# A change to a kernel

A Trainium2 kernel in raw Bass for eight cores. Each change is traced through the code before it is run; then its result is given, and at the end why.

## The inputs

From the reference program:

~~~python
kernel_name = 'mk_seq_postln_d1_jaxref_1024_1f0ce2'
~~~

The reference program's inputs, by name, type and shape, before any split over the cores:

~~~text
L0_attn_x: float32 [4, 4096, 1024]
L0_attn_W_in: float32 [1024, 1024]
L0_attn_b_in: float32 [1024]
L0_attn_B_mat: float32 [1024, 16]
L0_attn_C_mat: float32 [16, 1024]
L0_attn_W_B: float32 [1024, 1024]
L0_attn_b_B: float32 [1024]
L0_attn_W_D: float32 [1024, 1024]
L0_attn_b_D: float32 [1024]
L0_attn_W_out: float32 [1024, 1024]
L0_attn_b_out: float32 [1024]
L0_attn_W_ig: float32 [1024, 16]
L0_attn_b_ig: float32 [16]
L0_attn_W_fg: float32 [1024, 16]
L0_attn_b_fg: float32 [16]
L0_attn_gamma: float32 [1024]
L0_attn_beta: float32 [1024]
L0_ffn_w1: float32 [4096, 1024]
L0_ffn_conv_w: float32 [4096, 1, 3]
L0_ffn_conv_b: float32 [4096]
L0_ffn_w2: float32 [1024, 4096]
~~~

## The kernel

This version passes the check below. Parts that the changes do not touch are left out, as marked.

~~~python
import contextlib
import numpy as np
import ml_dtypes
import concourse.bass as bass
import concourse.mybir as mybir
from concourse.bass_utils import run_bass_kernel_spmd
F32 = mybir.dt.float32
BF16 = mybir.dt.bfloat16
I16 = mybir.dt.int16
F8 = mybir.dt.float8e4
AF = mybir.ActivationFunctionType
OP = mybir.AluOpType
AX = mybir.AxisListType.X
B, T, H, S, DH = 4, 4096, 1024, 16, 4096
EXT = T // 2 + 4
EXTP = 2176
EPS = 1e-5
NT = (EXT + 127) // 128
GM = 80
AW = 256
AWM = EXT - 7 * AW
NAG = 8
SW = 4 * AWM
RS = 5
NU = 32
NPRE = 8
GW = 256
NG = (T // 2) // GW
HW = GW + 2
NP = 16
RING = 48
MXP = 4
DQP = 10
QUANT_AT = {5: 0, 6: 1, 8: 2, 9: 3, 11: 4, 12: 5, 14: 6, 15: 7}
NSTEP = NP * (NG + 2) + 3
RQW = 384
def agroup(g):
    g0 = g * AW
    g1 = EXT if g == NAG - 1 else g0 + AW
    return g0, g1 - g0
def tile_group(t):
    g = min(t // 2, NAG - 1)
    return g, t - 2 * g
def tile_rows(t):
    return min(EXT, (t + 1) * 128) - t * 128
def group_tiles(g):
    return range(2 * g, 2 * g + 2) if g < NAG - 1 else range(2 * g, NT)
def tern_at(slot):
    k = slot - 16
# ... lines 50 to 71 stand in the diff
            s.append(tern_at(slot))
    return s
STREAM = build_stream()
# ... lines 75 to 92 stand in the diff
        return nc.dram_tensor(name, shape, dt, kind="ExternalInput").ap()
    x_tm = din("x_tm", [EXT, H])
    xo_fm = din("xo_fm", [NAG * 2 * 128, SW])
    xq_fm = din("xq_fm", [NPRE * 2 * 128, SW])
    W_in = din("W_in", [H, H])
    W_D = din("W_D", [H, H])
    W_out = din("W_out", [H, H])
# ... lines 100 to 115 left out
    qmask = din("qmask", [128, NT])
# ... lines 117 to 124 left out
    root = contextlib.ExitStack()
    st_b = contextlib.ExitStack()
    st_c = contextlib.ExitStack()
    def psum(stack, name, shape):
        return stack.enter_context(nc.psum_tensor(name, shape, F32))
# ... lines 130 to 134 left out
    off = (nc.sbuf_base + 31) // 32 * 32
    for reg, size in SIZES.items():
        start[reg] = fill[reg] = off
        off += size
# ... lines 139 to 148 left out
    dqcols = at("small", "dqcols", [128, NT])
# ... lines 150 to 155 left out
    s_qmask = at("small", "s_qmask", [128, NT])
    s_qm127 = at("small", "s_qm127", [128, NT])
# ... lines 158 to 161 left out
    tacc = at("small", "tacc", [128, 2 * NU])
# ... lines 163 to 172 left out
    for reg, n in (("win", "Win"), ("wdx", "WD"), ("wout", "Wout")):
        W_hi.append(at(reg, n + "_hi", [128, 8 * H], BF16))
        W_lo.append(at(reg, n + "_lo", [128, 8 * H], BF16))
    X_hi = [at("wdx", f"X_hi{i}", [128, 8 * AWM], BF16) for i in range(2)]
    X_lo = [at("wdx", f"X_lo{i}", [128, 8 * AWM], BF16) for i in range(2)]
# ... lines 178 to 180 left out
    pB_h = at("mid", "pB_h", [128, 8 * AWM], BF16)
    pB_l = at("mid", "pB_l", [128, 8 * AWM], BF16)
    yf = [at("mid", f"yf{i}", [128, AWM]) for i in range(2)]
    CA = at("mid", "CA", [81, H], BF16)
# ... lines 185 to 191 left out
    zS = [at("z", f"zS{i}", [128, 8 * AWM]) for i in range(2)]
# ... lines 193 to 199 left out
    ps_a = psum(st_b, "ps_a", [128, 2048])
    ps_tr = psum(st_b, "ps_tr", [128, 1024])
    ps_g = [psum(st_b, f"ps_g{i}", [128, 512]) for i in range(2)]
    st_b.close()
# ... lines 204 to 210 left out
    hpre = [at("stream", f"hpre{i}", [128, 2 * HW]) for i in range(2)]
# ... lines 212 to 215 left out
    hq_b = [at("mid", "hq_b0", [128, 32 * GW], BF16), at("z", "hq_b1", [128, 32 * GW], BF16)]
    hq_i = [at("mid", f"hq_i{i}", [128, 4 * GW], I16) for i in range(2)]
    dqs = [at("mid", f"dqs{i}", [128, HW]) for i in range(2)]
    o_t = [at("ladder", f"o_t{i}", [128, H]) for i in range(2)]
    sq_t = at("ladder", "sq_t", [128, H], BF16)
    ps_m1 = [psum(st_c, f"ps_m1_{i}", [128, 1024]) for i in range(2)]
    ps_o = psum(st_c, "ps_o", [128, 1024])
# ... lines 223 to 228 stand in the diff
    st_ld = [sem(f"st_ld{i}") for i in range(RS)]
    st_free = [sem(f"st_free{i}") for i in range(RS)]
    setup_v = sem("setup_v")
    ca_hi = sem("ca_hi")
    gt_mm = sem("gt_mm")
    gt_ev = sem("gt_ev")
    gt_tr = sem("gt_tr")
# ... lines 236 to 251 left out
    attn_mm = sem("attn_mm")
    xp_ev = sem("xp_ev")
    xp_hi = sem("xp_hi")
    xp_lo = sem("xp_lo")
    y_ev = sem("y_ev")
    y_hi = sem("y_hi")
    y_lo = sem("y_lo")
    z_ev = sem("z_ev")
# ... lines 260 to 273 left out
    dq_cp = sem("dq_cp")
# ... lines 275 to 279 left out
    h_ev = sem("h_ev")
# ... lines 281 to 301 left out
    def wait_loaded(eng, *item):
        i = PLACE[item]
        eng.wait_ge(st_ld[i % RS], 16 * (i // RS + 1))
    def wait_used(eng, *item):
        i = PLACE[item]
        eng.wait_ge(st_free[i % RS], i // RS + 1)
    def buf(*item):
        return stream[PLACE[item] % RS]
    def freed(*item):
        return st_free[PLACE[item] % RS]
# ... lines 312 to 325 stand in the diff
        eng.wait_ge(lad_g, LG * NT)
        eng.wait_ge(r1_st, 16 * NT)
        eng.wait_ge(r1q_st, 16 * (NT + 1))
    def x_index(kind, g, h):
        if kind == "xq":
            return 2 + 2 * g + h
        return h if g == 0 else 16 + 2 * g + h
# ... lines 333 to 338 left out
    def sp_tern_store(sp, w, i):
        k = (w - 1) * NU + i
# ... lines 341 to 354 left out
    def sp_stage_b(sp):
        lag = RS + 2
        for n in range(len(STREAM) + lag):
# ... lines 358 to 361 left out
            if n < len(STREAM):
# ... lines 363 to 365 left out
                if kind in ("xo", "xq"):
                    r0 = (2 * a + b) * 128
                    src = (xo_fm if kind == "xo" else xq_fm)[r0:r0 + 128, :]
# ... lines 369 to 378 left out
    def sp_group_r1q(sp, g):
        a0 = g * GW
        if g >= 2:
            sp.wait_ge(m1_mm, NP * (g - 1))
# ... lines 383 to 387 left out
    def sp_stage_c(sp):
        for i in range(4):
            sp.wait_ge(tb_st[i], 16 * NU // 4)
# ... lines 391 to 399 left out
        for i in range(4):
            sp.wait_ge(tb_st[i], 16 * 2 * NU // 4)
# ... lines 402 to 406 left out
        for L in range(1, NG + 2):
            g2 = L - 2
# ... lines 409 to 415 left out
            if L + 1 < NG:
                sp_group_r1q(sp, L + 1)
# ... lines 418 to 421 left out
        for i in range(2):
            sp.wait_ge(out_st[i], 16 * NG)
    def pe_fold_b(pe, c):
        wait_loaded(pe, "bt", 0, c)
        for nh in range(2):
            mm = pe.matmul(ps_tr[0:S, nh * 512:(nh + 1) * 512], bmt[:, c * S:(c + 1) * S],
                           buf("bt", 0, c)[:, nh * 512:(nh + 1) * 512],
                           start=(c == 0), stop=(c == 7))
        mm.then_inc(freed("bt", 0, c), 1)
    def pe_fold_rest(pe):
# ... lines 432 to 436 left out
        pe_chunk(pe, 5)
# ... lines 438 to 441 left out
        for c in range(8):
            mm = pe.matmul(ps_g[1][0:S, 1:2], bmt[:, c * S:(c + 1) * S], bbc[:, c:c + 1],
                           start=(c == 0), stop=(c == 7))
        mm.then_inc(bias_mm, 1)
        for c in range(8):
            wait_loaded(pe, "it", 0, c)
            for nh in range(2):
                mm = pe.matmul(ps_tr[0:GM, nh * 512:(nh + 1) * 512],
# ... lines 450 to 452 left out
            mm.then_inc(freed("it", 0, c), 1)
            if c in (2, 5):
                pe_chunk(pe, 6 + c // 3)
# ... lines 456 to 461 left out
    def pe_gates(pe, kind, g):
        n, bank, _ = gate_item(kind, g)
        slot = g % 2 if kind == "xo" else (g + 1) % 2
        w = agroup(g)[1] if kind == "xo" else AW
        o = ps_g[bank][0:GM, 0:w]
        if n == 0:
            pe.wait_ge(wg_lo, 1)
            pe.wait_ge(bias_v, 2)
        last = n - 2 if n <= NPRE else n - 1
        if last >= 0:
            pe.wait_ge(gate_sg, 2 * (last + 1))
            pe.wait_ge(gate_u, last + 1)
        for c in range(8):
            if c % 4 == 0:
                pe.wait_ge(x_hi, x_index(kind, g, c // 4) + 1)
                wait_used(pe, kind, g, c // 4)
            sh = WG_hi[:, c * GM:(c + 1) * GM]
            slo = WG_lo[:, c * GM:(c + 1) * GM]
            mh = X_hi[slot][:, c * AWM:c * AWM + w]
            ml = X_lo[slot][:, c * AWM:c * AWM + w]
            pe.matmul(o, sh, mh, start=(c == 0), stop=False)
            pe.matmul(o, slo, mh, start=False, stop=False)
            mm = pe.matmul(o, sh, ml, start=False, stop=(c == 7))
        mm.then_inc(gate_mm, 1)
    def pe_transposes(pe, t):
        g, si = tile_group(t)
        uw = tile_rows(t)
        pe.wait_ge(z_ev, 8 * (g + 1))
        if t >= 1:
            pe.wait_ge(lad_v, LV * (t - 1) + 4)
        for m in range(8):
            c0 = m * AWM + si * 128
            tr = pe.transpose(ps_tr[0:uw, m * 128:(m + 1) * 128],
# ... lines 495 to 506 stand in the diff
                if g == 0:
                    wait_used(pe, "w", ph, k)
                if ph == 0 and k % 4 == 0:
                    pe.wait_ge(x_hi, x_index("xo", g, k // 4) + 1)
                    wait_used(pe, "xo", g, k // 4)
                elif ph > 0:
                    pe.wait_ge((xp_lo, y_lo)[ph - 1], g * 8 + k + 1)
            mh = src_h[:, k * AWM:k * AWM + w]
            ml = src_l[:, k * AWM:k * AWM + w]
            pe.matmul(od, W_hi[ph][:, wc:wc + 128], mh, start=(k == 0), stop=False)
            pe.matmul(od, W_hi[ph][:, wc:wc + 128], ml, start=False, stop=False)
            mm = pe.matmul(od, W_lo[ph][:, wc:wc + 128], mh,
                           start=False, stop=(k == 7 and ph != 1))
        if ph == 1:
            if m == 0:
                pe.wait_ge(hs_lo, g + 1)
                pe.wait_ge(ca_hi, 4)
            mm = pe.matmul(od, CA[:, m * 128:(m + 1) * 128], hsA[g % 2][:, 0:w],
                           start=False, stop=True)
        mm.then_inc(attn_mm, 1)
    def pe_stage_b(pe):
        pe_chunk(pe, 0)
        pe.wait_ge(c_early, 16 * NEARLY)
        for c in range(8):
            pe_fold_b(pe, c)
            if c in (1, 3, 5):
                pe_chunk(pe, (c + 1) // 2)
        pe.nop().then_inc(gt_mm, 1)
        pe_chunk(pe, 4)
        pe.wait_ge(c_mid, 16 * NMID)
        pe_fold_rest(pe)
# ... lines 538 to 550 stand in the diff
                          ).then_inc(fin_mm, 1)
    def pe_m2(pe, g, j):
        si, r = divmod(j, 64)
        nh, c = divmod(r, 32)
        tn = 2 * g + si
        if j < 32 and c % 4 == 0:
            pe.wait_ge(q_cast, 8 * g + c // 4 + 1)
# ... lines 558 to 561 left out
        mm = pe.matmul(ps_o[:, nh * 512:(nh + 1) * 512],
                       hq_b[g % 2][:, c * GW + si * 128:c * GW + si * 128 + 128],
                       w2q[:, c * H + nh * 512:c * H + nh * 512 + 512],
                       start=(c == 0), stop=(c == 31))
        if c == 31:
            mm.then_inc(m2_mm, 1)
    def pe_m1(pe, L, p):
# ... lines 569 to 574 stand in the diff
            pe.wait_ge(w1_ld[p // 4], 16)
# ... lines 576 to 588 stand in the diff
            o = (t - 2 * g) * 128 + c0 - 1
            mm = pe.matmul(ps_t[:, o:o + c1 - c0],
                           dqcols[:, t:t + 1].to_broadcast([128, 128]), s_idf[:, c0:c1],
# ... lines 592 to 598 stand in the diff
        pe_dq(pe, 0)
# ... lines 600 to 607 stand in the diff
                for j in range(8 * p, 8 * p + 8):
                    pe_m2(pe, g2, j)
            if p == MXP + 1 and 0 <= q < NG:
                pe.wait_ge(mx_v, 3 * q + 2)
                if q >= 1:
                    pe.wait_ge(q_v, 8 * q)
                for si in range(2):
                    mm = pe.matmul(ps_s[:, si * 128:(si + 1) * 128],
                                   acol[q % 2][:, 4 + si:5 + si].to_broadcast([128, 128]),
                                   s_idf[:], start=True, stop=True)
# ... lines 618 to 625 stand in the diff
                for si in range(2):
                    tr = pe.transpose(ps_t[:, si * 128:(si + 1) * 128],
                                      rmax[:, si * 128:(si + 1) * 128], s_idf[:])
                tr.then_inc(mx_tr, 1)
    def dve_lo_stream(v, kind, g, h):
        slot = g % 2 if kind == "xo" else (g + 1) % 2
        s_ = slice(h * SW, (h + 1) * SW)
        v.wait_ge(x_hi, x_index(kind, g, h) + 1)
        v.tensor_sub(X_lo[slot][:, s_], buf(kind, g, h)[:], X_hi[slot][:, s_]
                     ).then_inc(freed(kind, g, h), 1)
    def dve_lo_weight(v, wi, c):
        s_ = slice(c * H, (c + 1) * H)
        v.wait_ge(w_hi, wi * 8 + c + 1)
        v.tensor_sub(W_lo[wi][:, s_], buf("w", wi, c)[:, 0:H], W_hi[wi][:, s_]
                     ).then_inc(freed("w", wi, c), 1)
    def dve_u(v, kind, g):
        n, bank, st = gate_item(kind, g)
        w = agroup(g)[1] if kind == "xo" else AW
        u = gs[st][64:80, AWM:AWM + w]
        v.wait_ge(gate_sg, 2 * n + 2)
        if kind == "xq" and g >= 2:
            v.wait_ge(scan_v, scan_index("xq", g - 2) + 1)
        if kind == "xo" and g >= 1:
            v.wait_ge(scan_v, scan_index("xo", g - 1) + 1)
        v.scalar_tensor_tensor(u, ps_g[bank][0:S, 0:w], bG[0:S, :], gs[st][32:48, 0:w],
                               OP.add, OP.mult).then_inc(gate_u, 1)
    def dve_scan(v, kind, g):
        n, bank, st = gate_item(kind, g)
        k = scan_index(kind, g)
        w = agroup(g)[1] if kind == "xo" else AW
        if kind == "xq" and g == 0:
            init = 0.0
        elif kind == "xo" and g == 0:
            init = hs0[:]
        else:
            pst = 1 + (g - 1) % 2 if kind == "xq" else gate_item("xo", g - 1)[2]
            pw = AW
            init = gs[pst][0:S, pw - 1:pw]
            v.wait_ge(scan_v, k)
        v.wait_ge(gate_u, n + 1)
        if kind == "xo" and g >= 2:
            v.wait_ge(hs_lo, g - 1)
        v.tensor_tensor_scan(gs[st][0:S, 0:w], gs[st][64:80, 0:w],
                             gs[st][64:80, AWM:AWM + w], init, OP.mult, OP.add
                             ).then_inc(scan_v, 1)
    def dve_hs_lo(v, g):
        w = agroup(g)[1]
        v.wait_ge(hs_hi, 2 * g + 2)
        v.tensor_sub(hsA[g % 2][32:48, 0:w], gs[g % 2][0:S, 0:w], hsA[g % 2][0:S, 0:w]
                     ).then_inc(hs_lo, 1)
    def dve_start(v):
# ... lines 677 to 681 left out
        for h in range(2):
            dve_lo_stream(v, "xo", 0, h)
# ... lines 684 to 697 left out
        for slot in range(5):
            dve_slot(v, slot)
# ... lines 700 to 702 left out
        dve_slot(v, 5)
# ... lines 704 to 707 left out
        for slot in (6, 7):
            dve_slot(v, slot)
# ... lines 710 to 714 left out
        for i in range(NPRE):
            dve_lo_stream(v, "xq", i, 0)
            if i == 0:
                dve_u(v, "xo", 0)
            else:
                dve_u(v, "xq", i - 1)
# ... lines 721 to 724 left out
                dve_scan(v, "xq", i - 1)
        dve_u(v, "xq", NPRE - 1)
        dve_scan(v, "xq", NPRE - 1)
# ... lines 728 to 733 left out
        dve_scan(v, "xo", 0)
        for c in range(8):
            if c == 4:
                dve_hs_lo(v, 0)
            dve_lo_weight(v, 1, c)
    def dve_tile(v, slot):
        t = tile_piece(slot, 1)
        if t is not None:
# ... lines 742 to 751 left out
        t = tile_piece(slot, 2)
        if t is not None:
# ... lines 754 to 759 left out
        t = tile_piece(slot, 3)
        if t is not None:
# ... lines 762 to 766 left out
        t = tile_piece(slot, 4)
        if t is not None:
# ... lines 769 to 776 left out
        t = tile_piece(slot, 7)
        if t is not None:
# ... lines 779 to 781 left out
        t = tile_piece(slot, 8)
        if t is not None:
# ... lines 784 to 786 left out
        t = tile_piece(slot, 9)
        if t is not None:
# ... lines 789 to 794 left out
    def dve_unit(v, slot):
        u = tern_at(slot - 1)
        if u and u[0] == "t2":
            k = (u[1] - 1) * NU + u[2]
            v.wait_ge(t2_sc, k + 1)
            if k >= 2:
                v.wait_ge(t2_cast, k - 1)
# ... lines 802 to 817 stand in the diff
            v.tensor_reduce(tsum[:], tacc[:].rearrange("p (c t) -> p c t", c=2), AX, OP.add
                            ).then_inc(fin_v, 1)
        if slot == FIN_SLOT + 1:
            v.wait_ge(fin_mm, 1)
            v.tensor_scalar(s_mean[:], ps_g[1][:, 0:2], 1.0 / (H * DH), 1e-5, OP.mult,
                            OP.max).then_inc(fin_v, 1)
            v.wait_ge(fin_v, 2)
# ... lines 825 to 835 stand in the diff
            if g >= 2 and m == 0:
                v.wait_ge(tr_pe, 2 * (g - 1))
            v.tensor_scalar(zS[g % 2][:, s_], od, s_binc[:, m:m + 1], None, OP.add
# ... lines 839 to 853 stand in the diff
            v.wait_ge(attn_mm, slot + 1)
# ... lines 855 to 866 stand in the diff
        for i in range(2):
            m = 2 * p + i
            k = 2 * n + i
            h = hpre[n % 2][:, i * HW:(i + 1) * HW]
            sa = sc_a[n % 2][:, i * GW:(i + 1) * GW]
            v.wait_ge(conv_a, k + 1)
            v.scalar_tensor_tensor(sa, h[:, 0:GW], s_cw[:, m:m + 1], sa, OP.mult, OP.add
                                   ).then_inc(conv_c, 1)
        for i in range(2):
            m = 2 * p + i
            k = 2 * n + i
            h = hpre[n % 2][:, i * HW:(i + 1) * HW]
# ... lines 879 to 882 left out
    def dve_evict(v, L, p):
        n = NP * L + p
        v.wait_ge(m1_mm, n + 1)
        if p == 0:
            v.wait_ge(dq_cp, L + 1)
        if n >= 2:
            v.wait_ge(conv_a, 2 * (n - 1))
# ... lines 890 to 896 stand in the diff
        ac = acol[q % 2]
        v.wait_ge(mx_tr, q + 1)
        v.tensor_reduce(ac[:, 0:2], ps_t[:, 0:GW].rearrange("p (c t) -> p c t", c=2),
                        AX, OP.max).then_inc(mx_v, 1)
        v.wait_ge(mx_v, 3 * q + 1)
        v.reciprocal(ac[:, 2:4], ac[:, 0:2]).then_inc(cw_v, 1)
        v.wait_ge(cw_v, 2 + q)
# ... lines 904 to 906 left out
    def dve_quant(v, q, j):
# ... lines 908 to 913 left out
        v.wait_ge(conv_s, NP * q + 2 * j + 2)
# ... lines 915 to 919 left out
    def dve_max(v, L, p):
        n = NP * L + p
        v.wait_ge(h_abs, n + 1)
        c = (NP + 1) * L + p
        if p == 0:
            if L >= 1:
# ... lines 926 to 932 left out
        if p == NP - 1:
            v.wait_ge(h_max, c + 1)
            if L >= 1:
                v.wait_ge(mx_tr, L)
            v.tensor_tensor(rmax[:], rmax2[:, 0:GW], rmax2[:, GW:2 * GW], op=OP.max
                            ).then_inc(h_max, 1)
    def dve_o_half(v, tn, nh):
        g, si = divmod(tn, 2)
        s_ = slice(nh * 512, (nh + 1) * 512)
        v.wait_ge(m2_mm, 2 * tn + nh + 1)
        if nh == 0:
            v.wait_ge(r1g_ld[tn % 2], 16 * (tn // 2 + 1))
            if tn >= 2:
                v.wait_ge(o_nrm, tn - 1)
        v.scalar_tensor_tensor(o_t[tn % 2][:, s_], ps_o[:, s_], acol[g % 2][:, 6 + si:7 + si],
                               o_t[tn % 2][:, s_], OP.mult, OP.add,
# ... lines 949 to 955 stand in the diff
        v.tensor_scalar(s_cw[:, 0:96], s_convw[:, 0:96], s_mean[:, 0:1], None, OP.mult
                        ).then_inc(cw_v, 1)
        v.wait_ge(cw_v, 1)
        for i in range(NSTEP):
            L, p = divmod(i, NP)
            q = L - 1
            if p == MXP + 1 and 0 <= q < NG:
# ... lines 963 to 968 stand in the diff
                dve_conv(v, i - 1)
            if 2 <= i <= NP * NG + 1:
                dve_max(v, *divmod(i - 2, NP))
            k = (i - 4) // 4 - 2 * NP // 4
# ... lines 973 to 979 stand in the diff
        wait_loaded(a, kind, g, h)
        if kind == "xq" and g == 1:
            a.wait_ge(attn_mm, 8)
            a.wait_ge(gate_mm, 1)
        elif kind == "xq" and g >= 2:
            a.wait_ge(gate_mm, gate_item("xq", g - 2)[0] + 1)
# ... lines 986 to 992 stand in the diff
        a.activation(W_hi[wi][:, c * H:(c + 1) * H], buf("w", wi, c)[:, 0:H], AF.Copy
                     ).then_inc(w_hi, 1)
    def act_gates(a, kind, g):
        n, bank, st = gate_item(kind, g)
        w = agroup(g)[1] if kind == "xo" else AW
        a.wait_ge(gate_mm, n + 1)
        if kind == "xq" and g >= 2:
            a.wait_ge(scan_v, scan_index("xq", g - 2) + 1)
        if kind == "xo" and g >= 1:
            a.wait_ge(scan_v, scan_index("xo", g - 1))
        for r in (slice(32, 48), slice(64, 80)):
            a.activation(gs[st][r, 0:w], ps_g[bank][r, 0:w], AF.Sigmoid, bias=bG[r, :]
                         ).then_inc(gate_sg, 1)
    def act_hs_hi(a, g):
# ... lines 1007 to 1013 stand in the diff
    def act_xtm_load(a, t):
        if t >= 1:
            a.wait_ge(lad_v, LV * (t - 1) + 5)
        else:
            a.wait_ge(ca_hi, 4)
        e = tile_rows(t)
        a.dma_start(out=xtm[0:e, :], in_=x_tm[t * 128:t * 128 + e, :]).then_inc(xtm_ld, 16)
    def act_start(a):
        for dst, src in ((s_binc, b_in_cols), (bmt, B_cols), (wigt, ig_cols), (wfgt, fg_cols)):
            a.dma_start(out=dst[:], in_=src[:]).then_inc(c_early, 16)
        act_hi_stream(a, "xo", 0, 0)
        act_hi_stream(a, "xo", 0, 1)
# ... lines 1026 to 1028 left out
        a.activation(CA[0:32, :], xtm[0:32, :], AF.Copy).then_inc(ca_hi, 1)
        a.activation(CA[32:64, :], xtm[32:64, :], AF.Copy).then_inc(ca_hi, 1)
        a.activation(t_s[64:81, :].bitcast(BF16)[:, 0:H], xtm[64:81, :], AF.Copy
                     ).then_inc(ca_hi, 1)
        for slot in range(4):
# ... lines 1034 to 1037 left out
        a.activation(t_s[0:S, :], ps_tr[0:S, :], AF.Copy).then_inc(gt_ev, 1)
        for slot in range(4, 8):
# ... lines 1040 to 1042 left out
        a.activation(t_s[0:GM, :], ps_tr[0:GM, :], AF.Copy).then_inc(wgt_ev, 1)
        a.wait_ge(wgt_tr, 1)
        a.activation(WG_hi[:].rearrange("p (c t) -> p c t", c=2),
                     ps_tr[:].rearrange("p (c t) -> p c t", c=2)[:, :, 0:4 * GM], AF.Copy
                     ).then_inc(wg_hi, 1)
        for i in range(NPRE):
            act_hi_stream(a, "xq", i, 0)
            act_hi_stream(a, "xq", i, 1)
            if i == 0:
                act_gates(a, "xo", 0)
            else:
                act_gates(a, "xq", i - 1)
        act_gates(a, "xq", NPRE - 1)
        for c in range(8):
            if c == 4:
                act_hs_hi(a, 0)
            act_hi_weight(a, 1, c)
    def act_tile(a, slot):
        t = tile_piece(slot, 4)
        if t is not None and t + 1 < NT:
            act_xtm_load(a, t + 1)
        t = tile_piece(slot, 6)
        if t is not None:
            e = tile_rows(t)
            a.wait_ge(lad_g, LG * t + 6)
            if t >= 1:
                a.wait_ge(r1_st, 16 * t)
            a.activation(ab[0:e, :], t_s[0:e, :], AF.Abs, bias=lc[0:e, 4:5]
                         ).then_inc(lad_a, 1)
        t = tile_piece(slot, 8)
        if t is not None:
            e = tile_rows(t)
            a.wait_ge(lad_v, LV * t + 9)
            a.wait_ge(lad_g, LG * t + 7)
            a.activation(ab[0:e, :], t_s[0:e, :], AF.Identity, bias=lc[0:e, 5:6],
                         scale=lc[0:e, 3:4]).then_inc(lad_a, 1)
            a.wait_ge(lad_a, LA * t + 2)
            a.dma_start(out=r1_hbm[t * 128:t * 128 + e, :], in_=ab[0:e, :]
                        ).then_inc(r1_st, 16)
        t = tile_piece(slot, 10)
        if t is not None:
            e = tile_rows(t)
            a.wait_ge(lad_v, LV * t + 11)
            a.wait_ge(r1q_st, 16 * (t + 1))
            a.activation(q_b[0:e, :], q_i[0:e, :], AF.Copy).then_inc(lad_a, 1)
            a.wait_ge(lad_a, LA * (t + 1))
# ... lines 1089 to 1103 stand in the diff
        if u:
            k = (u[1] - 1) * NU + u[2]
            wait_loaded(a, *u)
            d = buf(*u)[:, 0:1024]
            if u[0] == "t1":
                a.activation(d, d, AF.Abs, accum_out=tacc[:, k:k + 1]).then_inc(freed(*u), 1)
            else:
                if k == 0:
                    a.wait_ge(fin_v, 3)
                a.activation(d, d, AF.Identity, scale=trec[:, u[1] - 1:u[1]]
# ... lines 1114 to 1127 stand in the diff
            if c >= 2:
# ... lines 1129 to 1142 stand in the diff
        a.wait_ge(h_ev, n + 1)
        if n >= 2:
            a.wait_ge(conv_s, n - 1)
        for i in range(2):
            m = 2 * p + i
            a.activation(sc_a[n % 2][:, i * GW:(i + 1) * GW],
                         hpre[n % 2][:, i * HW + 1:i * HW + 1 + GW], AF.Identity,
                         bias=s_convb[:, m:m + 1], scale=s_cw[:, 32 + m:33 + m]
                         ).then_inc(conv_a, 1)
# ... lines 1152 to 1157 stand in the diff
        a.activation(hact[:, c0:c0 + 2 * GW], sc_a[n % 2][:], AF.Silu).then_inc(conv_s, 1)
        a.wait_ge(conv_s, n + 1)
        if n >= 2:
            a.wait_ge(h_max, (NP + 1) * ((n - 2) // NP) + (n - 2) % NP + 1)
        a.activation(habs[n % 2][:], hact[:, c0:c0 + 2 * GW], AF.Abs).then_inc(h_abs, 1)
    def act_cast(a, q, j):
        J = 8 * q + j
# ... lines 1165 to 1167 left out
        a.activation(hq_b[q % 2][:, j * 1024:(j + 1) * 1024], hq_i[J % 2][:], AF.Copy
# ... lines 1169 to 1176 left out
        a.wait_ge(o_col, OC * (tn + 1))
        a.activation(o_t[tn % 2][:], o_t[tn % 2][:], AF.Identity, bias=tcl[tn % 2][:, 9:10],
                     scale=tcl[tn % 2][:, 8:9]).then_inc(o_nrm, 1)
    def act_dq(a, g):
        a.wait_ge(dq_mm, g + 1)
        if g >= 2:
            a.wait_ge(h_ev, NP * (g - 1))
# ... lines 1184 to 1197 stand in the diff
                act_silu(a, i - 1)
            if p in QUANT_AT and 0 <= q < NG:
                act_cast(a, q, QUANT_AT[p])
            tn = (i - 9) // 8 - 2 * NP // 8
            if i % 8 == 1 and 0 <= tn < 2 * NG:
                act_o_square(a, tn)
# ... lines 1204 to 1213 stand in the diff
        slot = g % 2 if kind == "xo" else (g + 1) % 2
        s_ = slice(h * SW, (h + 1) * SW)
        gp.wait_ge(x_hi, x_index(kind, g, h) + 1)
        gp.tensor_sub(X_lo[slot][:, s_], buf(kind, g, h)[:], X_hi[slot][:, s_]
                      ).then_inc(freed(kind, g, h), 1)
    def pool_tile(gp, slot):
        t = tile_piece(slot, 0)
        if t is not None:
# ... lines 1222 to 1225 left out
        t = tile_piece(slot, 2)
        if t is not None:
# ... lines 1228 to 1234 left out
        t = tile_piece(slot, 5)
        if t is not None:
# ... lines 1237 to 1248 left out
        t = tile_piece(slot, 7)
        if t is not None:
# ... lines 1251 to 1260 left out
        t = tile_piece(slot, 8)
        if t is not None:
            e, b = tile_rows(t), LG * t
            gp.wait_ge(lad_v, LV * t + 10)
            gp.tensor_tensor(lc[0:e, 10:11], lc[0:e, 9:10], lc[0:e, 3:4], op=OP.mult
                             ).then_inc(lad_g, 1)
            gp.wait_ge(lad_g, b + 11)
            gp.tensor_tensor(lc[0:e, 11:12], lc[0:e, 10:11], s_qm127[0:e, t:t + 1],
                             op=OP.mult).then_inc(lad_g, 1)
    def pool_stage_b(gp):
        for i in range(NPRE):
# ... lines 1272 to 1278 stand in the diff
                k = (u[1] - 1) * NU + u[2]
                wait_used(gp, *u)
                if k >= 4:
                    gp.wait_ge(tb_st[k % 4], 16 * (k // 4))
# ... lines 1283 to 1288 stand in the diff
            if tn >= 2:
                gp.wait_ge(o_nrm, tn - 1)
            gp.tensor_tensor(c[:, 3:4], c[:, 0:1], c[:, 1:2], op=OP.add).then_inc(o_col, 1)
            gp.wait_ge(o_col, b + 1)
            gp.tensor_scalar(c[:, 4:5], c[:, 3:4], -1.0 / H, None, OP.mult
                             ).then_inc(o_col, 1)
            gp.wait_ge(o_col, b + 2)
# ... lines 1296 to 1328 left out
    root.close()
# ... lines 1330 to 1335 left out
def make_in_maps(inputs):
# ... lines 1337 to 1394 left out
    for c in range(8):
        b, half = c // 2, c % 2
        s = half * 2048
        lo, hi = s - 2, s + 2048 + 2
        xe = np.zeros((EXT, H), f32)
        a, bb = max(0, lo), min(T, hi)
        xe[a - lo:bb - lo] = x[b, a:bb]
        qm = np.zeros((EXTP,), f32)
        qm[a - lo:bb - lo] = 1.0
        m = dict(shared)
        m["x_tm"] = xe
        m["xo_fm"] = halves(np.stack([xe[g * AW:g * AW + AWM] for g in range(NAG)]))
# ... lines 1407 to 1411 left out
        m["qmask"] = np.ascontiguousarray(qm.reshape(NT, 128).T)
        m["hsel"] = np.full((GM, 1), float(half), f32)
        in_maps.append(m)
# ... lines 1415 to 1424 left out
~~~

## The check

Each version is built for the chip and then run in the instruction-level simulator with its race detector on. The run must end, and the outputs must be finite and agree with the reference within bounds. A version can fail by a data race, a semaphore race, a deadlock, NaN or inf, wrong values, a read of memory that it has not written, or a refusal by the build. The simulator fills memory that was never written with NaN and refuses most reads of bytes that still belong to an earlier tile. The race detector takes semaphore waits and drains, with what follows from them, as order. Queue order serves between TensorE's matmuls and transposes, except in the row-tile case below; on another engine it does not order a compute instruction's write after an earlier compute instruction's read, whatever the distance. It also counts as data races, when nothing orders them, two engines on one PSUM bank and 32-partition quadrant, reads included; two matmuls from different row tiles of one tiling mode into one bank and quadrant; and two Pool instructions in which different Q7 cores both read or both write the same 16 partitions, the cores being counted from each operand's start partition. A wait on an engine's compute instruction covers its earlier compute instructions. Most reads of SBUF or PSUM bytes last written under another tensor's name are refused, padding included.

## Change 1, to the kernel above

~~~diff
--- before.py
+++ after.py
@@ -50,22 +50,38 @@
     if 0 <= k < 2 * NU:
         return "t1", 1 + k // NU, k % NU
     p, m = divmod(slot - T2_SLOT, 8)
-    k = 6 * p + m - 1
-    if p >= 0 and 1 <= m <= 6 and k < 2 * NU:
+    k = 7 * p + m - 3
+    if p >= 0 and m < 7 and 0 <= k < 2 * NU:
         return "t2", 1 + k // NU, k % NU
     return None
-T2_SLOT = 24 + 2 * NU
+T2_SLOT = 16 + 2 * NU
 FIN_SLOT = 16 + 2 * NU
+NSLOT = 24 * NAG
+TAIL = 24 * (NAG - 2)
+FS = NSLOT - 16
+def slot_chunk(slot):
+    if slot < TAIL:
+        return slot // 24, slot // 8 % 3, slot % 8
+    k = (slot - TAIL) // 8
+    return NAG - 2 + k % 2, k // 2, slot % 8
+def phase_end(g, ph):
+    if g < NAG - 2:
+        return 24 * g + 8 * (ph + 1)
+    return TAIL + 16 * ph + 8 * (g - NAG + 2) + 8
+XO_AT, GATE_AT = {}, {}
+for _g in range(1, NAG):
+    _x, _t = (24 * _g - 14, 24 * _g - 4) if _g < NAG - 1 else (TAIL + 1, TAIL + 12)
+    XO_AT[_x], XO_AT[_x + 2] = (_g, 0), (_g, 1)
+    GATE_AT[_t] = _g
 def build_stream():
     s = [("xo", 0, 0), ("xo", 0, 1)]
     s += [("w", 0, c) for c in range(8)]
     s += [("bt", 0, c) for c in range(8)] + [("it", 0, c) for c in range(8)]
     s += [("xq", i, h) for i in range(NPRE) for h in range(2)]
     s += [("w", 1, c) for c in range(8)]
-    for slot in range(8, 24 * NAG):
-        g, r = divmod(slot, 24)
-        if r in (10, 12) and g + 1 < NAG:
-            s.append(("xo", g + 1, (r - 10) // 2))
+    for slot in range(8, NSLOT):
+        if slot in XO_AT:
+            s.append(("xo",) + XO_AT[slot])
         if slot < 16:
             s.append(("w", 2, slot - 8))
         if tern_at(slot):
@@ -75,18 +91,13 @@
 PLACE = {item: i for i, item in enumerate(STREAM)}
 def unit_block(w, i):
     return ((i // 4) * 128, (i % 4) * 1024) if w == 1 else (i * 128, 0)
-TILE_SLOTS = {0: 0, 9: 1}
-def tile_piece(slot, off):
-    g, r = divmod(slot, 24)
-    if g < NAG:
-        for first, si in TILE_SLOTS.items():
-            if r - off == first and g >= 1:
-                return 2 * (g - 1) + si
-        return None
-    v = slot - 24 * NAG - off
-    return 2 * (NAG - 1) + v // 9 if v >= 0 and v % 9 == 0 and v // 9 < 3 else None
-NSLOT = 24 * NAG
-LADDER_STEPS = 30
+TILE_AT = {24 * (g + 1) + 9 * i: 2 * g + i for g in range(NAG - 2) for i in range(2)}
+TILE_AT.update({NSLOT - 8 + 9 * i: 2 * (NAG - 2) + i for i in range(NT - 2 * (NAG - 2))})
+def tile_piece(place, off):
+    return TILE_AT.get(place - off)
+def step_places(i):
+    return (FS + i,) if i < 8 else (FS + 2 * i - 8, FS + 2 * i - 7)
+LADDER_STEPS = 2 * NP
 def build_nc():
     nc = bass.Bass("TRN2", target_bir_lowering=False)
     def din(name, shape, dt=F32):
@@ -223,6 +234,10 @@
     ps_t = psum(st_c, "ps_t", [128, 512])
     ps_s = psum(st_c, "ps_s", [128, 512])
     st_c.close()
+    st_d = contextlib.ExitStack()
+    ps_below = psum(st_d, "ps_below", [128, 3072])
+    ps_ts = psum(st_d, "ps_ts", [128, 1024])
+    st_d.close()
     c_early = sem("c_early")
     c_mid = sem("c_mid")
     c_late = sem("c_late")
@@ -312,14 +327,23 @@
     def wait_slot(eng, n):
         if n < 4:
             return
-        g, r = divmod(n - 4, 24)
-        ph, m = divmod(r, 8)
+        g, ph, m = slot_chunk(n - 4 if n < FS + 2 else n - 2)
         eng.wait_ge((xp_ev, y_ev, z_ev)[ph], g * 8 + m + 1)
+    def attn_bank(slot):
+        return slot % 4 if slot < FS else slot % 2
+    def xp_bufs(g):
+        return (X_hi[0], X_lo[0]) if g == NAG - 1 else (pB_h, pB_l)
+    def y_bufs(g):
+        if g < NAG - 2:
+            return X_hi[g % 2], X_lo[g % 2]
+        return (X_hi[1], X_lo[1]) if g == NAG - 2 else (pB_h, pB_l)
+    def m1_bank(n):
+        return ps_ts if n < NP and n % 2 == 0 else ps_m1[n % 2]
     def wait_stream_done(eng):
         for item in STREAM[-RS:]:
             wait_used(eng, *item)
     def wait_attention(eng, ph):
-        eng.wait_ge(attn_mm, 24 * (NAG - 1) + 8 * (ph + 1))
+        eng.wait_ge(attn_mm, phase_end(NAG - 1, ph))
     def wait_ladder(eng):
         eng.wait_ge(lad_v, LV * NT)
         eng.wait_ge(lad_a, LA * NT)
@@ -495,12 +519,12 @@
                               zS[g % 2][:, c0:c0 + uw], s_idf[:])
         tr.then_inc(tr_pe, 1)
     def pe_chunk(pe, slot):
-        g, r = divmod(slot, 24)
-        ph, m = divmod(r, 8)
+        g, ph, m = slot_chunk(slot)
         g0, w = agroup(g)
-        od = ps_a[:, (slot % 4) * 512:(slot % 4) * 512 + w]
+        b = attn_bank(slot)
+        od = ps_a[:, b * 512:b * 512 + w]
         wait_slot(pe, slot)
-        src_h, src_l = (pB_h, pB_l) if ph == 1 else (X_hi[g % 2], X_lo[g % 2])
+        src_h, src_l = ((X_hi[g % 2], X_lo[g % 2]), xp_bufs(g), y_bufs(g))[ph]
         for k in range(8):
             wc = k * H + m * 128
             if m == 0:
@@ -538,13 +562,12 @@
         pe_gates(pe, "xo", 0)
         for i in range(NPRE):
             pe_gates(pe, "xq", i)
-        for slot in range(8, NSLOT):
+        for slot in range(8, FS):
             pe_chunk(pe, slot)
             if tile_piece(slot, 0) is not None:
                 pe_transposes(pe, tile_piece(slot, 0))
-            g, r = divmod(slot, 24)
-            if r == 20 and g + 1 < NAG:
-                pe_gates(pe, "xo", g + 1)
+            if slot in GATE_AT:
+                pe_gates(pe, "xo", GATE_AT[slot])
             if slot == FIN_SLOT:
                 pe.wait_ge(fin_v, 1)
                 pe.matmul(ps_g[1][:, 0:2], s_ones[:], tsum[:], start=True, stop=True
@@ -569,6 +592,12 @@
         n = NP * L + p
         if n >= 2:
             pe.wait_ge(h_ev, n - 1)
+        if n == 0:
+            pe.wait_ge(dq_cp, 1)
+        if n == 1:
+            pe.wait_ge(y_ev, 8 * NAG)
+        if n == NP:
+            pe.wait_ge(z_ev, 8 * NAG)
         if p == 0:
             pe.wait_ge(r1t_ld[L % 2], 128 * (L // 2 + 1))
         if L == 0 and p % 4 == 0:
@@ -576,13 +605,15 @@
         for i in range(2):
             m = 2 * p + i
             for c in range(8):
-                mm = pe.matmul(ps_m1[n % 2][:, i * 512:i * 512 + HW],
+                mm = pe.matmul(m1_bank(n)[:, i * 512:i * 512 + HW],
                                w1q[:, c * DH + m * 128:c * DH + m * 128 + 128],
                                r1qg[L % 2][:, c * RQW + 1:c * RQW + 1 + HW],
                                start=(c == 0), stop=(c == 7))
         mm.then_inc(m1_mm, 1)
     def pe_dq(pe, g):
         pe.wait_ge(lad_g, LG * (2 * g + 3))
+        if g == 1:
+            pe.wait_ge(h_ev, NP)
         if g >= 2:
             pe.wait_ge(mx_v, 3 * (g - 2) + 1)
         for t, c0, c1 in ((2 * g, 1, 128), (2 * g + 1, 0, 128), (2 * g + 2, 0, 3)):
@@ -592,7 +623,6 @@
                            start=True, stop=True)
         mm.then_inc(dq_mm, 1)
     def pe_stage_c(pe):
-        pe.wait_ge(z_ev, 8 * NAG)
         pe.wait_ge(gate_sg, 2 * (NPRE + NAG))
         pe.wait_ge(gate_u, NPRE + NAG)
         pe.wait_ge(fin_v, 2)
@@ -600,8 +630,12 @@
         for i in range(NP * (NG + 2)):
             L, p = divmod(i, NP)
             q, g2 = L - 1, L - 2
-            if tile_piece(NSLOT + i, 0) is not None:
-                pe_transposes(pe, tile_piece(NSLOT + i, 0))
+            if i < NP:
+                pe_chunk(pe, FS + i)
+            if i < LADDER_STEPS:
+                for place in step_places(i):
+                    if tile_piece(place, 0) is not None:
+                        pe_transposes(pe, tile_piece(place, 0))
             if i == 2 * NP:
                 pe.wait_ge(lad_v, LV * NT)
             if g2 >= 0:
@@ -618,8 +652,8 @@
                 mm.then_inc(s2_bc, 1)
             if L < NG:
                 pe_m1(pe, L, p)
-            if p == DQP and L + 1 < NG:
-                pe_dq(pe, L + 1)
+            if i == NP or L >= 1 and p == DQP and L + 1 < NG:
+                pe_dq(pe, 1 if i == NP else L + 1)
             if p == MXP and 0 <= q < NG:
                 pe.wait_ge(h_max, (NP + 1) * (q + 1))
                 pe.wait_ge(dq_cp, min(L, NG - 1) + 1)
@@ -802,16 +836,15 @@
             v.tensor_scalar(tk[k % 2][:], buf(*u)[:, 0:1024], 1.49, -1.49, OP.min, OP.max
                             ).then_inc(freed(*u), 1)
     def dve_beside(v, slot):
-        g, r = divmod(slot, 24)
-        if r in (11, 13) and g + 1 < NAG:
-            dve_lo_stream(v, "xo", g + 1, (r - 11) // 2)
+        if slot - 1 in XO_AT:
+            dve_lo_stream(v, "xo", *XO_AT[slot - 1])
         if 8 <= slot < 16:
             dve_lo_weight(v, 2, slot - 8)
-        if r == 22 and g + 1 < NAG:
-            dve_u(v, "xo", g + 1)
-            dve_scan(v, "xo", g + 1)
-        if r == 0 and 1 <= g < NAG:
-            dve_hs_lo(v, g)
+        if slot - 2 in GATE_AT:
+            dve_u(v, "xo", GATE_AT[slot - 2])
+            dve_scan(v, "xo", GATE_AT[slot - 2])
+        if slot - 4 in GATE_AT:
+            dve_hs_lo(v, GATE_AT[slot - 4])
         if slot == FIN_SLOT:
             for i in range(2 * NU - RS, 2 * NU):
                 wait_used(v, "t1", 1 + i // NU, i % NU)
@@ -825,11 +858,11 @@
             v.reciprocal(trec[:], s_mean[:]).then_inc(fin_v, 1)
         dve_tile(v, slot)
     def dve_slot(v, slot):
-        g, r = divmod(slot, 24)
-        ph, m = divmod(r, 8)
+        g, ph, m = slot_chunk(slot)
         g0, w = agroup(g)
         s_ = slice(m * AWM, m * AWM + w)
-        od = ps_a[:, (slot % 4) * 512:(slot % 4) * 512 + w]
+        b = attn_bank(slot)
+        od = ps_a[:, b * 512:b * 512 + w]
         c = g * 8 + m
         if ph == 0:
             v.wait_ge(attn_mm, slot + 1)
@@ -839,15 +872,16 @@
                             ).then_inc(xp_ev, 1)
             dve_unit(v, slot)
             v.wait_ge(xp_hi, c + 1)
-            v.tensor_sub(pB_l[:, s_], zS[g % 2][:, s_], pB_h[:, s_]).then_inc(xp_lo, 1)
+            hi, lo = xp_bufs(g)
+            v.tensor_sub(lo[:, s_], zS[g % 2][:, s_], hi[:, s_]).then_inc(xp_lo, 1)
             dve_beside(v, slot)
         elif ph == 1:
             dve_unit(v, slot)
             if m < 7:
                 dve_beside(v, slot)
             v.wait_ge(y_hi, c + 1)
-            v.tensor_sub(X_lo[g % 2][:, s_], yf[m % 2][:, 0:w], X_hi[g % 2][:, s_]
-                         ).then_inc(y_lo, 1)
+            hi, lo = y_bufs(g)
+            v.tensor_sub(lo[:, s_], yf[m % 2][:, 0:w], hi[:, s_]).then_inc(y_lo, 1)
             if m == 7:
                 dve_beside(v, slot)
         else:
@@ -855,12 +889,13 @@
             v.wait_ge(xp_ev, 8 * (g + 1))
             v.scalar_tensor_tensor(zS[g % 2][:, s_], od, s_boutc[:, m:m + 1],
                                    zS[g % 2][:, s_], OP.add, OP.add).then_inc(z_ev, 1)
-            dve_unit(v, slot)
-            dve_beside(v, slot)
+            if slot < FS:
+                dve_unit(v, slot)
+                dve_beside(v, slot)
     def dve_stage_b(v):
         dve_start(v)
         v.wait_ge(c_late, 16 * NLATE)
-        for slot in range(8, NSLOT):
+        for slot in range(8, FS):
             dve_slot(v, slot)
     def dve_conv(v, n):
         p = n % NP
@@ -890,7 +925,7 @@
             v.wait_ge(conv_d, 2 * (n - 1))
         v.scalar_tensor_tensor(
             hpre[n % 2][:].rearrange("p (c t) -> p c t", c=2),
-            ps_m1[n % 2][:].rearrange("p (c t) -> p c t", c=2)[:, :, 0:HW], 1.0,
+            m1_bank(n)[:].rearrange("p (c t) -> p c t", c=2)[:, :, 0:HW], 1.0,
             dqs[L % 2][:, None, :].to_broadcast([128, 2, HW]),
             OP.mult, OP.mult).then_inc(h_ev, 1)
     def dve_mx(v, q):
@@ -949,7 +984,7 @@
                                accum_out=tcl[tn % 2][:, nh:nh + 1]).then_inc(o_ev, 1)
     def dve_stage_c(v):
         wait_stream_done(v)
-        wait_attention(v, 2)
+        wait_attention(v, 1)
         v.wait_ge(t2_cast, 2 * NU)
         for i in range(4):
             v.wait_ge(tb_st[i], 16 * 2 * NU // 4)
@@ -963,6 +998,8 @@
                 dve_mx(v, q)
             if p in QUANT_AT and 0 <= q < NG:
                 dve_quant(v, q, QUANT_AT[p])
+            if i < NP:
+                dve_slot(v, FS + i)
             if i < NP * NG:
                 dve_evict(v, L, p)
             if 1 <= i <= NP * NG:
@@ -973,7 +1010,8 @@
             if i % 4 == 0 and 0 <= k < 4 * NG:
                 dve_o_half(v, k // 2, k % 2)
             if i < LADDER_STEPS:
-                dve_tile(v, NSLOT + i)
+                for place in step_places(i):
+                    dve_tile(v, place)
     def act_hi_stream(a, kind, g, h):
         slot = g % 2 if kind == "xo" else (g + 1) % 2
         s_ = slice(h * SW, (h + 1) * SW)
@@ -986,7 +1024,7 @@
         elif kind == "xo" and g == 1:
             a.wait_ge(gate_mm, gate_item("xq", 6)[0] + 1)
         elif kind == "xo" and g >= 2:
-            a.wait_ge(attn_mm, 24 * (g - 1))
+            a.wait_ge(attn_mm, phase_end(g - 2, 2))
         a.activation(X_hi[slot][:, s_], buf(kind, g, h)[:], AF.Copy).then_inc(x_hi, 1)
     def act_hi_weight(a, wi, c):
         wait_loaded(a, "w", wi, c)
@@ -1007,7 +1045,7 @@
         w = agroup(g)[1]
         a.wait_ge(scan_v, scan_index("xo", g) + 1)
         if g >= 2:
-            a.wait_ge(attn_mm, 24 * (g - 2) + 16)
+            a.wait_ge(attn_mm, phase_end(g - 2, 1))
         for r in (0, 64):
             a.activation(hsA[g % 2][r:r + S, 0:w], gs[g % 2][0:S, 0:w], AF.Copy
                          ).then_inc(hs_hi, 1)
@@ -1089,15 +1127,14 @@
             a.dma_start(out=r1q_hbm[t * 128:t * 128 + e, :], in_=q_b[0:e, :]
                         ).then_inc(r1q_st, 16)
     def act_beside(a, slot):
-        g, r = divmod(slot, 24)
-        if r in (10, 12) and g + 1 < NAG:
-            act_hi_stream(a, "xo", g + 1, (r - 10) // 2)
+        if slot in XO_AT:
+            act_hi_stream(a, "xo", *XO_AT[slot])
         if 8 <= slot < 16:
             act_hi_weight(a, 2, slot - 8)
-        if r == 21 and g + 1 < NAG:
-            act_gates(a, "xo", g + 1)
-        if r == 23 and g + 1 < NAG:
-            act_hs_hi(a, g + 1)
+        if slot - 1 in GATE_AT:
+            act_gates(a, "xo", GATE_AT[slot - 1])
+        if slot - 3 in GATE_AT:
+            act_hs_hi(a, GATE_AT[slot - 3])
         if slot == 20:
             act_xtm_load(a, 0)
         u = tern_at(slot)
@@ -1114,14 +1151,13 @@
                              ).then_inc(t2_sc, 1)
         act_tile(a, slot)
     def act_slot(a, slot):
-        g, r = divmod(slot, 24)
-        ph, m = divmod(r, 8)
+        g, ph, m = slot_chunk(slot)
         g0, w = agroup(g)
         s_ = slice(m * AWM, m * AWM + w)
         c = g * 8 + m
         if ph == 0:
             a.wait_ge(xp_ev, c + 1)
-            a.activation(pB_h[:, s_], zS[g % 2][:, s_], AF.Copy).then_inc(xp_hi, 1)
+            a.activation(xp_bufs(g)[0][:, s_], zS[g % 2][:, s_], AF.Copy).then_inc(xp_hi, 1)
         elif ph == 1:
             od = ps_a[:, (slot % 4) * 512:(slot % 4) * 512 + w]
             a.wait_ge(attn_mm, slot + 1)
@@ -1129,14 +1165,14 @@
                 a.wait_ge(y_lo, c - 1)
             a.activation(yf[m % 2][:, 0:w], od, AF.Tanh).then_inc(y_ev, 1)
             a.wait_ge(y_ev, c + 1)
-            a.activation(X_hi[g % 2][:, s_], yf[m % 2][:, 0:w], AF.Copy).then_inc(y_hi, 1)
+            a.activation(y_bufs(g)[0][:, s_], yf[m % 2][:, 0:w], AF.Copy).then_inc(y_hi, 1)
         act_beside(a, slot)
     def act_stage_b(a):
         act_start(a)
         a.wait_ge(pad_v, 1)
         a.dma_start(out=r1q_hbm[EXT:EXTP, :], in_=q_b[0:EXTP - EXT, :]
                     ).then_inc(r1q_st, 16)
-        for slot in range(8, NSLOT):
+        for slot in range(8, FS):
             act_slot(a, slot)
     def act_tap(a, n):
         p = n % NP
@@ -1152,6 +1188,8 @@
     def act_silu(a, n):
         c0 = (n % (RING // 2)) * 2 * GW
         a.wait_ge(conv_d, 2 * n + 2)
+        if n == NP:
+            wait_attention(a, 2)
         if n >= RING // 2:
             a.wait_ge(q_v, (n - RING // 2) // 2 + 1)
             a.wait_ge(h_abs, n - RING // 2 + 1)
@@ -1184,14 +1222,14 @@
         a.activation(dqs[g % 2][:], ps_t[:, 0:HW], AF.Copy).then_inc(dq_cp, 1)
     def act_stage_c(a):
         wait_stream_done(a)
-        wait_attention(a, 2)
+        wait_attention(a, 1)
         a.wait_ge(t2_cast, 2 * NU)
         a.wait_ge(cw_v, 1)
         for i in range(NSTEP):
             L, p = divmod(i, NP)
             q = L - 1
-            if i == 0:
-                act_dq(a, 0)
+            if i in (0, NP):
+                act_dq(a, i // NP)
             if i < NP * NG:
                 act_tap(a, i)
             if 1 <= i <= NP * NG:
@@ -1204,10 +1242,11 @@
             tn = (i - 10) // 8 - 2 * NP // 8
             if i % 8 == 2 and 0 <= tn < 2 * NG:
                 act_o_norm(a, tn)
-            if p == DQP + 1 and L + 1 < NG:
+            if L >= 1 and p == DQP + 1 and L + 1 < NG:
                 act_dq(a, L + 1)
             if i < LADDER_STEPS:
-                act_tile(a, NSLOT + i)
+                for place in step_places(i):
+                    act_tile(a, place)
             if i == LADDER_STEPS:
                 wait_ladder(a)
     def pool_lo_stream(gp, kind, g, h):
@@ -1272,7 +1311,7 @@
             pool_lo_stream(gp, "xq", i, 1)
         gp.wait_ge(setup_v, 5)
         gp.wait_ge(c_late, 16 * NLATE)
-        for slot in range(8, NSLOT + LADDER_STEPS):
+        for slot in range(8, FS):
             pool_tile(gp, slot)
             u = tern_at(slot - 1)
             if u and u[0] == "t2":
@@ -1283,6 +1322,9 @@
                 gp.tensor_copy(tb[k % 4][:], tk[k % 2][:], saturate=False
                                ).then_inc(t2_cast, 1)
     def pool_stage_c(gp):
+        for i in range(LADDER_STEPS):
+            for place in step_places(i):
+                pool_tile(gp, place)
         for tn in range(2 * NG):
             c, b = tcl[tn % 2], OC * tn
             gp.wait_ge(o_ev, 2 * tn + 2)
~~~

### Trace

1. The diff, in order.
- t2 units move: `T2_SLOT` 88 to 80, `k = 7 * p + m - 3`.
- `slot_chunk`/`phase_end`: groups 0–5 keep 24 slots each; groups 6 and 7 interleave by phase from `TAIL`=144. `NSLOT`=192, `FS`=176.
- `XO_AT`/`GATE_AT` hold stream and gate places.
- `TILE_AT` and `step_places` move the ladder.
- `ps_below`/`ps_ts` are a new PSUM view.
- `wait_slot`, `attn_bank`, `xp_bufs`, `y_bufs`, `m1_bank` choose banks and buffers.
- PE, DVE, ACT and Pool loops stop stage B at 176; the last 16 chunks run inside stage C.

2. Slot order. Slots 144–151 are g6 ph0, 152–159 g7 ph0, 160–167 g6 ph1, 168–175 g7 ph1, 176–183 g6 ph2, 184–191 g7 ph2. `phase_end(6,2)`=144+32+8=184 and `phase_end(7,1)`=176 agree. `phase_end(5,2)`=144.

3. Is the t2 schedule complete? k=0 needs p=0, m=3: slot 83. k=63 gives 7p+m=66: p=9, m=3, slot 155. m=7 is skipped. `dve_unit` uses slot-1 and reaches 156, below 176. FIN_SLOT is 80; `fin_v` 3 comes at slot 82 or after in DVE, while ACT waits `fin_v,3` at slot 83. Before this, DVE at 80–82 needs nothing from ACT 83 except the phase evictions of its own slots. Slots 80–82 are g=3, r=8..10, ph1. `dve_slot` for 82 waits `y_hi` of slot 82, which ACT posts earlier. It closes.

4. XO places. For g=1: `24-14`=10 and 12, gate 20, as before. For g=6: 130, 132, gate 140. For g=7: 145, 147, gate 156. `act_hi_stream` g=7 waits `attn_mm >= phase_end(5,2)`=144. X_hi[1] was last read by g5 ph2 at 136–143, and ACT at slot 145 waits for `attn_mm` 144 before that cast. PE at slot 152 waits `x_hi` with `x_index("xo",7,0)`=30, posted at ACT slot 145. DVE lows come at slots 146 and 148 and are waited by `wait_used`. Stream order: XO items are appended in slot order, and t2 units at those slots too, ACT loading xo before the unit; consistent.

5. Gates for g=7 at PE slot 156, ACT at 157, DVE u/scan at 158, hs_hi at 159, hs_lo at 160. PE consumes `hs_lo` 8 at slot 168, g=7 ph1. The sequence is feasible. `pe_gates` waits `gate_sg` and `gate_u` of the earlier gate. `act_hs_hi` g=7 waits `phase_end(5,1)`=136. For g=6: gate 140, hs_hi 143, hs_lo 144, used at PE 160. DVE at 160 ph1 runs `dve_beside` before `y_hi`. For m=7 beside comes after; none of these places depends on that.

6. `wait_slot`. For n<178 it waits chunk n-4. n=176 waits slot 172, g7 ph1 m4, `y_ev >= 61`. n=177 waits 173. n≥178 waits n-2. Banks: slot 176 uses bank 0 and follows slot 172 (172%4=0); 177 bank 1 follows 173. 178 bank 0 waits 176. In stage C banks 0 and 1 of `ps_a` alone are used. `y_ev` ordering: 60 for g7 m3 is 7*8+3+1; g6 and g7 are in sequence, so monotonic. `z_ev` for 176–191: g6 49..56, g7 57..64; monotonic.

7. Buffers. `xp_bufs(6)` is pB, `xp_bufs(7)` is X[0]. X[0] holds xo 6, read by PE slots 144–151. ACT writes X_hi[0] at slot 152 after `xp_ev` 57, which follows `attn_mm` 153. Ordered. `y_bufs(6)` is X[1], holding xo 7, read at 152–159: ACT at slot 160 waits `attn_mm 161`. `gates xo 7` also reads X[1] at PE after chunk 156, before PE 161. The DVE writes follow `y_hi`. `y_bufs(7)` is pB, read by g6 ph1, 160–167; ACT at 168 waits 169. PE's g7 ph2 reads pB at 184. `y_lo`, `xp_lo` counts g*8+k+1 are in order. pB for g6 xp at slot 144 follows g5 ph1 reads at 128–135.

8. zS: DVE slot 152 (g7) writes zS[1] `od + bias`; g5's transposes must finish: `tr_pe >= 2*(g-1)`=12, tiles 0..11. TILE_AT for g=5, t=10 and 11 is at 144 and 153. PE issues t=11 transposes after chunk 153. DVE at slot 152 m=0 waits `tr_pe` 12; PE chunk 153 does not need slot 152 of DVE, as `wait_slot(153)` waits 149. For g=6, slot 144 waits `tr_pe` 10: t=9 sits at 129. Transposes at 153 wait `lad_v >= LV*10+4`, from tile 10's DVE pieces at offsets 1 and 2, places 145 and 146, before DVE 152. But dve_tile runs in `dve_beside`, which at ph0 follows `xp_lo`; slot 146 precedes 152. Piece 1 of t=10 at DVE 145. z_ev 48 is posted in 143. It closes.

9. ACT and DVE cross waits. Does PE at slot 152 need `x_hi` 31 and DVE lows? Yes and these are at 145–148. PE slot 160 needs `xp_lo` 49 at DVE 144. No cycle. Tile 11, places 153 to 163, finishes before 176.

10. Late tiles: `TILE_AT` base 184: t=12 at 184, 13 at 193, 14 at 202, 15 at 211, 16 at 220; NT=17 since EXT=2052. `step_places`: i<8 gives 176+i; i=8 gives 184,185; i=31 gives 230,231. t=16's offset 10 is 230. All covered. Place 184 is at step 8, when PE has issued chunk 184. t=12 needs `z_ev` 56 (g6, chunk 183, DVE step 7). t=13 at step 12 (place 192,193), place 202 at i=17, t=14 needs `z_ev` 64, posted at DVE step 15.

11. PE step 12's transposes for t=13 wait `lad_v >= LV*12+4`, pieces 185 and 186 at DVE steps 8 and 9. DVE step 9 needs PE steps ≤9. Step 17's t=14: piece 2 of t=13 is place 195, DVE step 13. Step 21 (place 211) for t=15: piece at 204, step 18. Step 26 (220): 213, step 22. Fine. Pieces waiting on `lad_a` at ACT places lag similarly. DVE piece 1 of t=13 at place 194, step 13, after PE step 12. A tile's DVE piece 7 may wait on ACT piece 6 at an earlier or same step; ACT step contents rely on DVE step i for tap and silu, so a same-step pair needs inspection.

12. Places 2j and 2j+1 now share a step. ACT piece 6 of t=12 is place 190, step 11; DVE piece 7 is 191, step 11, at step end. ACT tile 6 waits `lad_g LG*t+6` from Pool piece 5, place 189. ACT step 11: tap 11 needs `h_ev` 12, DVE step 11's evict, earlier in DVE's step than its tile pieces. ACT silu 10 needs `conv_d` 22 from DVE step 11's conv 10, needing `conv_a` 22, ACT tap at step 10. DVE `dve_max` at step 11 is n=9, `h_abs` 10, ACT step 10. All precede DVE's tile. ACT piece 8 waits `lad_v LV*t+9`, DVE piece 7, one place earlier, which waits on ACT piece 6. ACT piece 10 waits DVE piece 9. Fine.

13. Stage C's PSUM. The st_b layout is ps_a banks 0–3, ps_tr 4–5, ps_g 6–7. st_c is ps_m1_0 banks 0–1, ps_m1_1 2–3, ps_o 4–5, ps_t 6, ps_s 7. `ps_ts` is banks 6–7. For n<16, even n uses ps_ts and odd n ps_m1[1], banks 2–3; chunks use 0–1 and transposes 4–5. Even n writes banks 6–7, where dq uses 6: n=0 waits `dq_cp` 1. Odd n=1 waits `y_ev` 64, which frees banks 2–3. Banks 6–7 gate reads are covered by `gate_sg`, `gate_u`, `fin_v`. n=16 uses ps_m1[0], banks 0–1, and waits `z_ev` 64. `pe_dq(1)` at i=16 waits `h_ev` 16, past n=14's read of bank 6.

14. Deadlock on `dq`. PE's i=16: m1 (n=16) is issued before dq(1), then DVE evict n=16 waits `dq_cp` 2, ACT `act_dq` 1 at step 16. ACT reaches step 16 after silu 14 in step 15. `pe_dq(1)` waits `lad_g LG*5`, tiles 0..4; done. Initial `pe_dq(0)`: `lad_g LG*3`. Fine. PE's `mx_tr` transpose into ps_t at i=20 follows `dq_cp` 2 via `min(L,..)+1`. ACT dq(2) at L=1.

15. SBUF regions. Stage C puts w1q/r1qg and others over earlier regions. DVE writes dqs, hq_i in `mid`, hq_b0 in `mid` over pB and `yf`; X lies in `wdx`, hq_b1 in `z` over zS. Before g7 ph2 reads pB, `act_dq(0)` writes dqs in `mid` at ACT step 0, after `wait_attention(a,1)` (`attn_mm` 176). Does dqs overlap pB? `at("mid",…)` fills positions not printed; hidden lines 204–210 decide. The ladder's tiles need `ab`, `t_s`, `xtm`, q_b. Also rmax, hact, and the W_out matrices: `wout` is read until chunk 191, X[1] in `wdx` until 183. Among the printed new waits is `wait_attention(a,2)` before silu n=16 (hact's ring second part); SP's `wait_attention` calls are unprinted and unchanged.

16. SP's stage C loads w1 and r1q into regions; its waits at 391–399 and 402–406 are left out but use `wait_attention`, which now means phase_end(7,ph): ph 0 is 160, ph 1 is 176, ph 2 is 192. Previously ph 1 was 184, after which `win`, pB and the g7 X buffers as xo were free. A use such as `wait_attention(sp,1)` before overwriting `wdx` would now pass while X[1] is read by chunks 176–183. wdx holds WD (ph 1) and X_hi/X_lo, both declared `at("wdx", …)`. In the old code X[1] was read in ph 2 too, so a loader of X's bytes had to wait ph 2 already; ph 2 still covers everything. WD alone ends at 176 and `phase_end(7,1)` covers it. `win` ends at 160, equal to `phase_end(7,0)`. These hold.

17. Would SP waiting ph 2 for something the first m1 needs hang? PE step 0 m1 waits `w1_ld[0]` and `r1t_ld[0]`, before chunk 177 at step 1. If `w1q` chunks or r1qg load after `attn_mm` 192, PE stops at step 0 for ever. The w1 load is in four parts; where `w1q` sits is unprinted (w1q is 8*DH elements). Win_hi+Win_lo take 32 KiB; lines 391–399 stand unaltered between the two `tb_st` waits. SP's first two group loads come in 391–399, left out. These decide but cannot be judged; the change was arranged with ph 0/1 freed early.

18. dqs in mid: a write by ACT at step 0 after `attn_mm` 176 against pB reads in 184–191. A mid layout with hq_b0 (16 KiB), hq_i (4 KiB), dqs (2 KiB) from the start of `mid` versus pB: AWM=2052-1792=260, pB_h and pB_l 4160 B each, yf 1040 B each, CA 2 KiB. If stage C begins at `mid`'s base, hq_b0 covers unprinted items, pB, yf and CA, up to 16 KiB; hq_i and dqs lie 16–22 KiB in. pB would need unprinted predecessors over 8 KiB to reach dqs at 20 KiB. hq_b0 is first written by act_cast at q=0, i=21, after silu 16's `wait_attention(a,2)`. hq_i is written by DVE from the same step, and DVE's own `attn_mm` waits cover it. The new guard sits where the `mid`/`z`/hact risk starts.

19. ACT stage C: `sq_t`, `o_t` are in `ladder`, waited by `wait_ladder` at i=32; ACT's first o_square is i≥41. LADDER_STEPS 32 covers. Loads of o_t by SP wait in `wait_ladder` as before. r1q group 7's store and load use `r1q_st`; group loads at L+1: tile 16 ends at step 31, hidden group waits.

20. Weighing. Every printed cross-engine order, the riskiest being X[0]/X[1]/pB rotation and even-n m1 in banks 6–7, closes by `attn_mm`, `z_ev 64` and `dq_cp 1`. What stays open is SBUF overlap of hpre, sc_a and dqs with live data, and SP's unprinted waits. The forecast leans to a pass, with a data race as the chief alternative.

Verdict before the run: it passes the check (chance of passing: 66 in 100).

### Result

The version passed the check. It also gave the right result on a Trainium2 chip.

## Why change 1 passed

A near version failed with a data race:

~~~text
PsumBankConflict: PSUM bank conflict (core 0): PE WRITE(ps_a) and the earlier DVE READ(ps_a) both use PSUM bank 0, partitions 0-31, and nothing orders them: the earlier instruction is DVE instruction #545 and engine PE is only synchronized with DVE instructions through #544.
[cut]
~~~

From that version to this one:

~~~diff
--- before.py
+++ after.py
@@ -99,5 +99,4 @@
     return (FS + i,) if i < 8 else (FS + 2 * i - 8, FS + 2 * i - 7)
 LADDER_STEPS = 2 * NP
-LADDER_STEPS = 30
 def build_nc():
     nc = bass.Bass("TRN2", target_bir_lowering=False)
@@ -329,5 +328,5 @@
         if n < 4:
             return
-        g, ph, m = slot_chunk(n - 4 if n < FS + 4 else n - 2)
+        g, ph, m = slot_chunk(n - 4 if n < FS + 2 else n - 2)
         eng.wait_ge((xp_ev, y_ev, z_ev)[ph], g * 8 + m + 1)
     def attn_bank(slot):
~~~

The easiest place to break is the change of bank rule inside `ps_a`. Up to slot 175 `attn_bank` gives `slot % 4`; from `FS` = 176 it gives `slot % 2`, so a bank's previous user is two slots back, not four. Slot 176 follows slot 172 in bank 0 and 177 follows 173 in bank 1, so `n - 4` still serves those two. Slot 178 returns to bank 0, which DVE reads for slot 176. The line `slot_chunk(n - 4 if n < FS + 2 else n - 2)` makes PE wait for slot 176's `z_ev` at 6·8+0+1 = 49, an increment carried by the DVE instruction that reads `od`.

With `FS + 4`, slot 178 waited for slot 174's `y_ev` (63), an ACT event that says nothing of DVE's slot-176 read. The message shows this: a PE write and an earlier DVE read of `ps_a` in bank 0, with PE synchronized only through #544. Instruction #545 is slot 176's `scalar_tensor_tensor`: slots 160 to 175 are phase 1, whose banks ACT reads, and from slot 180 on each chunk waits for the DVE read two slots back. Slot 179 against 177 in bank 1 has the same gap by the code; the message shown does not name it.

The rule, two engines never unordered on one bank and quadrant, comes from the message and the Trainium skill's page "PSUM — Partial Sum Buffer", which reports a hardware error for it.

The trace in hindsight. The forecast was right. Step 6 decided it: "178 bank 0 waits 176" is the very order that the near version lacked.

False or loose steps:
- Step 3, "`fin_v` 3 comes at slot 82 or after": the reciprocal stands in the `FIN_SLOT + 1` block, slot 81.
- Step 15, "DVE writes dqs": ACT writes them, in `act_dq`. The same sentence gives DVE hq_b0, which ACT writes in `act_cast`.
- Step 18, "over 8 KiB", is true but loose: pB_h and pB_l fill 8,320 B, so reaching past 20,480 B takes more than 12,160 B of predecessors.

Steps 15, 17 and 18 rested on left-out placements and SP loads. The passing run and the chip's right result settle, for this version, the doubts over region overlap and a stall on `w1_ld`. The other line that differs, `LADDER_STEPS = 30`, is a separate fault by the code: steps 0 to 29 end at place 227, so tile 16's places 228 to 230 never run and `wait_ladder` cannot pass. The message shown does not report it.

To carry over. When a change shortens the rotation of PSUM banks part-way through a loop, recompute for the first slots after the switch which earlier slot last used the bank, and check that the wait covers the engine that read it.
